# A change to a kernel

A Trainium2 kernel in raw Bass. Each change is traced through the code before it is run; then its result is given, and at the end why.

## The inputs

From the reference program:

~~~python
kernel_name = 'mk_flamingo_gated_d2_seqx_r2_3e72f8'
~~~

The reference program's inputs, by name, type and shape:

~~~text
x: float32 [2, 2048, 512]
ctx_1024: float32 [2, 154, 512]
mask_BxSxS2_ik0: int32 [2, 2048, 154]
g_xattn: float32 [2]
g_ffn: float32 [2]
L0_xattn_wq_w: float32 [512, 512]
L0_xattn_wk_w: float32 [512, 512]
L0_xattn_wv_w: float32 [512, 512]
L0_xattn_dense_w: float32 [512, 512]
L0_xattn_wq_b: float32 [512]
L0_xattn_wk_b: float32 [512]
L0_xattn_wv_b: float32 [512]
L0_xattn_dense_b: float32 [512]
L0_ffn_W1: float32 [512, 2048]
L0_ffn_b1: float32 [2048]
L0_ffn_W2: float32 [2048, 512]
L0_ffn_b2: float32 [512]
L1_xattn_Wq: float32 [512, 512]
L1_xattn_bq: float32 [512]
L1_xattn_Wk: float32 [512, 512]
L1_xattn_bk: float32 [512]
L1_xattn_Wv: float32 [512, 512]
L1_xattn_bv: float32 [512]
L1_xattn_qn_scale: float32 [512]
L1_xattn_qn_bias: float32 [512]
L1_xattn_kn_scale: float32 [512]
L1_xattn_kn_bias: float32 [512]
L1_xattn_vn_scale: float32 [512]
L1_xattn_vn_bias: float32 [512]
L1_xattn_Wo: float32 [512, 512]
L1_xattn_bo: float32 [512]
L1_ffn_w1: float32 [512, 2048]
L1_ffn_b1: float32 [2048]
L1_ffn_w2: float32 [2048, 512]
L1_ffn_b2: float32 [512]
~~~

## The kernel

This version passes the check below. Parts that the changes do not touch are left out, as marked.

~~~python
import concourse.bass as bass
from concourse import mybir
from concourse.alu_op_type import AluOpType as ALU
from contextlib import ExitStack
from dataclasses import dataclass
import math
import numpy as np
DT = mybir.dt
F32, F32R, BF16, F16, I32 = DT.float32, DT.float32r, DT.bfloat16, DT.float16, DT.int32
ACT = mybir.ActivationFunctionType
AX = mybir.AxisListType
B, S, D = 2, 2048, 512
KEYS, HEADS, DH = 154, 16, 32
INNER = 2048
P = 128
KT = D // P
MT = INNER // P
GH = P // DH
CHUNK = 512
QT = CHUNK // P
CPB = S // CHUNK
NCH = B * CPB
TAIL = KEYS - P
SLOT = 32
KPAD = P + SLOT
BIG = float(2.0 ** 100)
LN_EPS, HEAD_LN_EPS = 1e-5, 1e-6
ROUND_256 = float(1.5 * 2 ** 15)
ROUND_4 = float(1.5 * 2 ** 21)
HALF_STEP = 0.125
# ... lines 31 to 36 stand in the diff
MASKS = BD_AT + 19712
SMALL = MASKS + 3712
KEYS_AT = 29 * T2
MIDDLE = 42 * T2
LATE = 67 * T2
LAST = 95 * T2
ODD = 103 * T2
def hi_lo_matmul(nc, out, lhs, rhs, first, last):
    passes = ((0, 0), (0, 1), (1, 0))
    for n, (a, b) in enumerate(passes):
        done = nc.tensor.matmul(out, lhs[a], rhs[b], start=first and n == 0,
                                stop=last and n == len(passes) - 1)
    return done
@dataclass
class Keys:
# ... lines 52 to 59 stand in the diff
    def __init__(self, nc, ctx, prefix):
        self.nc, self.ctx, self.prefix, self.sems = nc, ctx, prefix, []
        ctx.callback(self.end)
# ... lines 63 to 72 left out
class Place:
    def __init__(self, nc, prefix):
        self.nc, self.prefix = nc, prefix
    def at(self, name, offset, shape, dt=F32):
        with ExitStack() as skip:
            if offset:
                skip.enter_context(self.nc.sbuf_tensor(f"{self.prefix}_{name}_skip", [P, offset // 4], F32))
            return skip.enter_context(self.nc.sbuf_tensor(f"{self.prefix}_{name}", shape, dt))
    def small(self, offset, group):
        room = [offset]
        def place(name, shape):
            tensor = self.at(f"{group}_{name}", room[0], shape)
            room[0] += -(-4 * math.prod(shape[1:]) // 32) * 32
            assert room[0] <= KEYS_AT
            return tensor
        return place
def constants_phase(nc, ident, ident_bf, gates, ident_dram, gates_dram):
    with ExitStack() as ctx:
# ... lines 91 to 98 left out
        def _(act):
            act.wait_ge(loaded, 32)
            nc.scalar.activation(gates[:, :], gates[:, :], ACT.Tanh).then_inc(cast, 1)
            nc.scalar.activation(ident_bf[:, :], ident[:, :], ACT.Copy).then_inc(cast, 1)
class Front:
    def __init__(self, nc, ctx, pre, w, given):
# ... lines 105 to 107 left out
        base = dict(ctx=MIDDLE + 13 * T2, wk=KEYS_AT, wv=LAST, wq=0, wd=LAST)
        self.hi, self.lo, self.raw = ({x: place.at(f"{x}_{y}", o + T8 * i, [P, KT * D], dt)
                                       for x, o in base.items()}
                                      for i, y, dt in ((0, "hi", F32R), (1, "lo", F32R), (1, "raw", F32)))
# ... lines 112 to 119 left out
    def pair(self, name):
        return self.hi[name], self.lo[name]
    def after(self, name, half=-1):
# ... lines 123 to 128 left out
    def round_hi(self, act, name):
        x = name.rstrip("01")
        act.wait_ge(self.loaded[name], 16)
        for a, b in self.parts[name]:
            self.nc.scalar.activation(self.hi[x][:, a:b], self.raw[x][:, a:b], ACT.Copy).then_inc(self.s_hi, 1)
    def take_lo(self, dve, name):
        x = name.rstrip("01")
        for i, (a, b) in enumerate(self.parts[name]):
            dve.wait_ge(self.s_hi, self.after(name, i))
            self.nc.vector.tensor_tensor(self.lo[x][:, a:b], self.raw[x][:, a:b],
                                         self.hi[x][:, a:b].bitcast(F32), ALU.subtract).then_inc(self.s_lo, 1)
def layer_phase(nc, pre, w, ident, ident_bf, gate, gate_f, norm, place, x_in, front, ahead, src,
                mid, dst):
    with ExitStack() as ctx:
        n = Named(nc, ctx, pre + "lay")
        at = place.at
# ... lines 145 to 152 stand in the diff
        ctx_v = [x[:, :].rearrange("p (b k c) -> p b k c", b=B, k=KT) for x in ctx_v]
        k_nat = at("k_nat", MIDDLE + 21 * T2, [P, 2 * B, D])
        v_nat = at("v_nat", LATE + 6 * T8, [P, B, D])
        kv_rows = at("kv_rows", LATE + 6 * T8 + 2 * T2, [P, 2, D])
        v_rows = at("v_rows", LATE + 3 * T8, [P, 2, D])
        k_all = at("k_all", LATE + 4 * T8, [P, B, KT, KPAD])
        pick_raw = at("pick_raw", MIDDLE + T2, [P, 2 * KT, P])
        qT0 = None if norm else [at(f"qT0_{x}", EARLY + i * T8, [P, KT, CHUNK], F32R)
                                 for i, x in enumerate(("hi", "lo"))]
        if norm:
            qn = at("qn", EARLY, [P, QT, D])
            mask_main = at("mask_main", EARLY + 4 * T2, [P, QT, CHUNK], BF16)
            mask_tail = at("mask_tail", MIDDLE + 4 * T2, [P, CHUNK], BF16)
# ... lines 166 to 170 left out
        maxes = at("maxes", MIDDLE, [P, QT, P])
        pick = at("pick", MIDDLE + T2, [P, 2 * KT, P], F32R)
        negT = at("negT", MIDDLE + 3 * T2, [P, CHUNK], F32R)
        qT1 = [at(f"qT1_{x}", MIDDLE + 5 * T2 + i * T8, [P, KT, CHUNK], F32R)
               for i, x in enumerate(("hi", "lo"))]
        p_main = at("p_main", MIDDLE + 13 * T2, [P, 2, GH, CHUNK])
        p_tail = at("p_tail", MIDDLE + 21 * T2, [P, KT, CHUNK])
        xT = [at(f"xT_{x}", LATE + i * T8, [P, KT, CHUNK], F32R) for i, x in enumerate(("hi", "lo"))]
# ... lines 179 to 185 left out
        e_main = at("e_main", ODD, [P, KT, DH])
        e_tail = at("e_tail", ODD + 512, [P, DH])
        rs = at("rs", ODD + 640, [P, KT, QT, GH])
        LAG, HB, AB = 3, 4, 3
        tile_at = [0, T8] + [KEYS_AT + T8 * i for i in range(3)] + [MIDDLE + T2 + T8 * i for i in range(5)]
        tile_at += [LATE + T8 * i for i in range(4)] + [LAST + T8 * i for i in range(2)]
        tw_hi = [at(f"tw{m}_hi", o, [P, 2, D], F32R) for m, o in enumerate(tile_at)]
        tw_lo = [at(f"tw{m}_lo", o + 2 * T2, [P, 2, D], F32R) for m, o in enumerate(tile_at)]
        tw_raw = [at(f"tw{m}_raw", o + 2 * T2, [P, 2, D]) for m, o in enumerate(tile_at)]
        full = [at(f"full{i}", EARLY + T2 * i, [P, CHUNK]) for i in range(2)]
        h_at = [EARLY + (2 + 2 * i) * T2 for i in range(2)] + [MIDDLE + (21 + 2 * i) * T2 for i in range(2)]
        h = [[at(f"h{i}_{x}", o + T2 * k, [P, CHUNK], F32R) for i, o in enumerate(h_at)]
             for k, x in enumerate(("hi", "lo"))]
        xTf = [at(f"xTf_{x}", EARLY + 10 * T2 + T8 * i, [P, KT, CHUNK], F32R)
               for i, x in enumerate(("hi", "lo"))]
        out_bias = at("out_bias", KEYS_AT + 3 * T8, [P, D])
        if norm:
            grid = [at(f"grid{i}", EARLY + (6 + i) * T2, [P, CHUNK]) for i in range(2)]
            at_grid = [at(f"at_grid{i}", o, [P, CHUNK]) for i, o in enumerate(
                (EARLY + 8 * T2, EARLY + 9 * T2, EARLY + 19 * T2))]
            at_next = [at(f"at_next{i}", o, [P, CHUNK]) for i, o in enumerate((EARLY + 18 * T2, MIDDLE))]
# ... lines 207 to 210 left out
        hold, gather = small("hold", [P, 1]), small("gather", [P, HEADS])
# ... lines 212 to 220 left out
        bank = [n.ps(f"bank{i}", [P, 512]) for i in range(2)]
        score = n.ps("score", [P, GH, 512])
        values = n.ps("values", [P, 512])
        sums = n.ps("sums", [P, 512])
# ... lines 225 to 227 left out
        kv_zeroed, kv_ps, kv_bias = n.sem("kv_zeroed"), n.sem("kv_ps"), n.sem("kv_bias")
        kv_st, kv_agg, kv_eps, kv_rs = (n.sem(s) for s in ("kv_st", "kv_agg", "kv_eps", "kv_rs"))
        k_col_done, k_norm, kT_ps, k_out = (n.sem(s) for s in ("k_col_done", "k_norm", "kT_ps", "k_out"))
        k_hi, bd_done, k_lo = n.sem("k_hi"), n.sem("bd_done"), n.sem("k_lo")
        v_scaled, v_ready, v_placed = n.sem("v_scaled"), n.sem("v_ready"), n.sem("v_placed")
        consts_in, x_loaded, mask_loaded = n.sem("consts_in"), n.sem("x_loaded"), n.sem("mask_loaded")
        xg_loaded, last_loaded = n.sem("xg_loaded"), n.sem("last_loaded")
        zeroed, ones_set = n.sem("zeroed"), n.sem("ones_set")
# ... lines 236 to 247 left out
        score_ps, exp_done = n.sem("score_ps"), n.sem("exp_done")
# ... lines 249 to 271 left out
        src_v, mid_v, dst_v = (x.rearrange("(c q p) n -> c p q n", q=QT, p=P) for x in (src, mid, dst))
        w1_v = w["w1"].rearrange("(k p) (m c) -> m p k c", p=P, c=P)
        w2_v = w["w2"].rearrange("(m p) n -> m p n", p=P)
# ... lines 275 to 280 stand in the diff
        kT_bank = lambda b, t: score[:, 2 + t // 2, :] if b == 0 else (values if t < 2 else sums)[:, :]
        @block.sync
        def _(sp):
# ... lines 284 to 303 left out
                        sp.wait_ge(maskT_done, g - 1)
                    sp.dma_start(maskT_in[:, g % 2, :], w["maskT"][it, i]).then_inc(maskT_in_sem[g % 2], 16)
            def load_residual(i):
# ... lines 307 to 313 stand in the diff
                sp.dma_start(x_in[:, :, :], src_v[last]).then_inc(last_loaded, 16)
            def store(i):
                if i < NCH:
# ... lines 317 to 349 left out
            sp.dma_start(pick_raw[:, :, :], w["pick"]).then_inc(consts_in, 16)
            sp.dma_start(e_main[:, :, :], w["e_main"]).then_inc(consts_in, 16)
            sp.dma_start(e_tail[:, :], w["e_tail"]).then_inc(consts_in, 16)
            sp.dma_start(gather[:, :], w["gather"]).then_inc(consts_in, 16)
# ... lines 354 to 367 left out
            sp.wait_ge(kv_ps, 8)
# ... lines 369 to 401 left out
            for i in range(NCH, 2 * NCH):
                if i + 2 < 2 * NCH or (ahead and i + 2 == 2 * NCH):
                    load(i + 2)
                if ahead and i == 2 * NCH - 1:
                    for name, done in (("wq", 2), ("wk", 4), ("ctx0", 10), ("ctx1", 10)):
                        sp.wait_ge(h_used, MT * last + done)
# ... lines 408 to 420 left out
        def _(pool):
# ... lines 422 to 424 left out
            nc.gpsimd.memset(keys.v_tail[:, :, :, :], 0.0).then_inc(kv_zeroed, 1)
            nc.gpsimd.memset(keys.bd[:, :, :, :, :].bitcast(F32), 0.0).then_inc(kv_zeroed, 1)
            nc.gpsimd.memset(maxes[:, :, :], 0.0).then_inc(zeroed, 1)
            if norm:
                nc.gpsimd.memset(grid_bias[:, 0:1], -ROUND_4).then_inc(zeroed, 1)
                nc.gpsimd.memset(grid_bias[:, 1:2], 0.25 - ROUND_4).then_inc(zeroed, 1)
                nc.gpsimd.memset(grid_bias[:, 2:3], TO_GRID).then_inc(zeroed, 1)
# ... lines 432 to 438 stand in the diff
                    .then_inc(k_col_done, 1)
            def rstd_of(it, mv_done, eps_done, done, m, r, e):
                pool.wait_ge(mv_done, QT * it + QT)
                nc.gpsimd.tensor_tensor(r[:, :], m[:, :, 1], e, ALU.add).then_inc(eps_done, 1)
                pool.wait_ge(eps_done, it + 1)
                nc.gpsimd.tensor_tensor(r[:, :], r[:, :], minus_half[:, :], ALU.pow)\
                    .then_inc(done, 1)
# ... lines 446 to 449 left out
            def add_bias(i, rows):
# ... lines 451 to 454 left out
                to = x_in if i == last else xg
                nc.gpsimd.tensor_tensor(to[:, :, :], to[:, :, :],
                                        rows[:, :].unsqueeze(1).broadcast_to([P, QT, D]),
                                        ALU.add).then_inc(xg_done, 1)
            def widen(it, ts):
                pool.wait_ge(recip_done, it + 1)
                for t in ts:
                    if KT * it + t >= RB:
                        pool.wait_ge(rT_ps, KT * it + t - RB + 1)
                    nc.gpsimd.tensor_copy(
                        r_wide[:, t % RB, :, :].rearrange("p q (j d) -> p (q j) d", j=GH),
                        rs[:, t, :, :].rearrange("p q j -> p (q j)").unsqueeze(2)
                        .broadcast_to([P, QT * GH, DH])).then_inc(widened, 1)
            def weights_lo(m):
                for i in range(2):
                    pool.wait_ge(w_hi, 2 * m + i + 1)
                    nc.gpsimd.tensor_tensor(tw_lo[m][:, i, :], tw_raw[m][:, i, :],
                                            tw_hi[m][:, i, :].bitcast(F32), ALU.subtract)\
# ... lines 473 to 480 left out
            if not given:
                x_rstd_of(0)
# ... lines 483 to 491 stand in the diff
            x_rstd_of(1)
            if norm:
# ... lines 494 to 526 left out
        def _(act):
            def pick_front():
                act.wait_ge(consts_in, n_consts)
                for k in range(2):
                    nc.scalar.activation(pick[:, k * KT:(k + 1) * KT, :],
                                         pick_raw[:, k * KT:(k + 1) * KT, :], ACT.Copy)\
                        .then_inc(pick_done, 1)
            def k_out_of(b):
                if norm:
                    act.wait_ge(k_col_done, 1)
                for t in range(KT):
                    act.wait_ge(kT_ps, b * KT + t // 2 * 2 + 2)
                    src = kT_bank(b, t)[:, (t % 2) * 256:(t % 2) * 256 + KPAD]
                    if norm:
                        nc.scalar.activation(k_all[:, b, t, :], src, ACT.Identity,
                                             scale=k_col[:, 0, t:t + 1],
                                             bias=k_col[:, 1, t:t + 1]).then_inc(k_out, 1)
                    else:
                        nc.scalar.activation(k_all[:, b, t, :], src, ACT.Copy,
                                             scale=float(DH) ** -0.5).then_inc(k_out, 1)
            def k_hi_of(b):
# ... lines 548 to 569 stand in the diff
                for k in ks:
                    act.wait_ge(xT_ps, KT * i + k + 1)
                    nc.scalar.activation((xT if i < NCH else xTf)[0][:, k, :],
                                         (bank if i <= NCH else tr)[k % 2][:, :], ACT.Copy)\
# ... lines 574 to 579 left out
            def q_front_norm(it, ts):
                for t in ts:
# ... lines 582 to 586 left out
                    nc.scalar.activation(qT1[0][:, t, :], q_raw[:, t, :], ACT.Copy)\
                        .then_inc(q_hi, 1)
            def neg_front(it):
                act.wait_ge(neg_ps, it + 1)
                nc.scalar.activation(negT[:, :], sums[:, :], ACT.Copy, scale=-1.0)\
                    .then_inc(neg_done, 1)
            def exps_tail(it):
                for t in range(KT):
                    act.wait_ge(score_ps, NS * it + t + 1)
                    if it:
                        act.wait_ge(p_used, KT * (it - 1) + t + 1)
                    nc.scalar.activation(p_tail[:, t, :], score[:, t, :], ACT.Exp).then_inc(exp_done, 1)
            def exps_main(it, t):
                if KT * it + t >= 2:
                    act.wait_ge(p_used, KT * it + t - 1)
                for j in range(GH):
                    act.wait_ge(score_ps, NS * it + KT + GH * t + j + 1)
                    nc.scalar.activation(p_main[:, t % 2, j, :], score[:, j, :], ACT.Exp)\
                        .then_inc(exp_done, 1)
            def c_evict(it, t):
# ... lines 607 to 609 left out
                nc.scalar.activation(c_sb[:, it % 2, t, :], values[:, :], ACT.Copy).then_inc(c_out, 1)
            def s_evict(it):
                act.wait_ge(p_used, KT * it + KT)
# ... lines 613 to 619 stand in the diff
                    act.wait_ge(c_normed, KT * it + t + 1)
                    nc.scalar.activation(cT[0][:, t, :], c_sb[:, it % 2, t, :], ACT.Copy)\
                        .then_inc(cT_hi, 1)
            def weights_hi(m):
                for i, ready in enumerate((w1_in, w2_in)):
                    act.wait_ge(ready[m % WB], 16 * (m // WB + 1))
                    nc.scalar.activation(tw_hi[m][:, i, :], tw_raw[m][:, i, :], ACT.Copy)\
                        .then_inc(w_hi, 1)
            def relu_hi(u):
# ... lines 629 to 636 left out
                nc.scalar.activation(h[0][u % HB][:, :], full[u % 2][:, :], ACT.Copy)\
# ... lines 638 to 777 left out
        def _(dve):
# ... lines 779 to 792 left out
            def mask_front(it):
                dve.wait_ge(mask_loaded, 16 * it + 16)
                if it:
                    dve.wait_ge(max_ps, NM * it)
                nc.vector.tensor_scalar(mask_add[:, :, :], mask_in[:, :, :], 0, -BIG,
                                        ALU.is_equal, ALU.mult).then_inc(mask_done, 1)
            def maskT_front(it, i):
                g = PIECES * it + i
                dve.wait_ge(maskT_in_sem[g % 2], 16 * (g // 2) + 16)
                if it:
                    dve.wait_ge(score_ps, NS * it if i else NS * (it - 1) + KT)
                nc.vector.tensor_scalar(mask_main[:, i - 1, :] if i else mask_tail[:, :],
                                        maskT_in[:, g % 2, :], 0, -BIG, ALU.is_equal,
                                        ALU.mult).then_inc(maskT_done, 1)
            def xT_front(i, ks=range(KT)):
                to, ps = (xT if i < NCH else xTf), (bank if i <= NCH else tr)
# ... lines 809 to 813 left out
            def q_front(it, ts):
                for t in ts:
                    hi, lo = qT_of(it)
                    dve.wait_ge(q_hi, KT * it + t + 1)
                    nc.vector.scalar_tensor_tensor(lo[:, t, :], bank[t % 2][:, :],
                                                   q_col[:, 1, t:t + 1],
                                                   hi[:, t, :].bitcast(F32), ALU.add,
                                                   ALU.subtract).then_inc(q_lo, 1)
# ... lines 822 to 839 left out
            def qT_front(it, ts):
                for t in ts:
                    dve.wait_ge(q_hi, KT * it + t + 1)
                    nc.vector.tensor_tensor(qT1[1][:, t, :], q_raw[:, t, :],
                                            qT1[0][:, t, :].bitcast(F32), ALU.subtract)\
                        .then_inc(q_lo, 1)
            def max_of(it, m):
                t, q = m // QT, m % QT
                dve.wait_ge(max_ps, NM * it + m + 1)
                heads = score[:, 2 * (m % 2):2 * (m % 2) + 2, 0:2 * KEYS]\
                    .rearrange("p a (h k) -> p a h k", h=2)
                to = maxes[:, q, :].rearrange("p (j c) -> p j c", c=DH)[:, :, t]
                nc.vector.tensor_reduce(to, heads, AX.X, ALU.max).then_inc(max_done, 1)
# ... lines 853 to 861 left out
            def lo_of(it, t):
                dve.wait_ge(cT_hi, KT * it + t + 1)
                nc.vector.tensor_tensor(cT[1][:, t, :], c_sb[:, it % 2, t, :],
                                        cT[0][:, t, :].bitcast(F32), ALU.subtract).then_inc(cT_lo, 1)
# ... lines 866 to 870 left out
            def y_back(it, q):
# ... lines 872 to 874 left out
                to = (x_in if it == last else xg)[:, q, :]
                nc.vector.scalar_tensor_tensor(to, bank[q % 2][:, :], gate, to, ALU.mult, ALU.add).then_inc(y_done, 1)
            def weights_lo_late(m):
                for i in range(2):
                    dve.wait_ge(w_hi, 2 * m + i + 1)
                    nc.vector.tensor_tensor(tw_lo[m][:, i, :], tw_raw[m][:, i, :],
                                            tw_hi[m][:, i, :].bitcast(F32), ALU.subtract)\
                        .then_inc(w_lo_late, 1)
            def relu_lo(u):
                dve.wait_ge(h_hi, u + 1)
                nc.vector.tensor_tensor(h[1][u % HB][:, :], full[u % 2][:, :],
                                        h[0][u % HB][:, :].bitcast(F32), ALU.subtract)\
# ... lines 887 to 894 left out
            def gelu_parts(u):
                s = u % 2
                dve.wait_ge(gridded, u + 1)
                nc.vector.scalar_tensor_tensor(full[s][:, :], grid[s][:, :], ROUND_256 - ROUND_4,
                                               full[s][:, :], ALU.add, ALU.subtract)\
                    .then_inc(dist, 1)
                dve.wait_ge(ends, 2 * (u + 1))
                nc.vector.tensor_tensor(at_next[s][:, :], at_next[s][:, :], at_grid[u % AB][:, :],
                                        ALU.subtract).then_inc(slope, 1)
# ... lines 904 to 917 left out
            def rounded_lo(u):
                dve.wait_ge(h_hi, u + 1)
                nc.vector.scalar_tensor_tensor(h[1][u % HB][:, :], at_grid[u % AB][:, :], -ROUND_256,
                                               h[0][u % HB][:, :].bitcast(F32), ALU.add,
                                               ALU.subtract).then_inc(h_lo, 1)
            def y_plain(f):
# ... lines 924 to 926 left out
                for q in range(QT):
                    if f == last:
                        dve.wait_ge(h_row, q + 1)
                    nc.vector.scalar_tensor_tensor(xg[:, q, :], score[:, q, :], gate_f, xg[:, q, :],
                                                   ALU.mult, ALU.add).then_inc(yf_done, 1)
            def y_add_bias(f):
# ... lines 933 to 936 left out
                for q in range(QT):
                    nc.vector.tensor_tensor(y_at[:, q, :], score[:, q, :], out_bias[:, :], ALU.add)\
                        .then_inc(y_bias, 1)
            def y_rounded(f, q):
                dve.wait_ge(y_bias, QT * f + q + 1)
                nc.vector.tensor_scalar(y_at[:, q, :], y_at[:, q, :], ROUND_256, ROUND_256, ALU.add,
                                        ALU.subtract).then_inc(y_round, 1)
# ... lines 944 to 948 left out
            def kv_evict(u):
# ... lines 950 to 953 left out
                dve.wait_ge(kv_ps, u + 1)
# ... lines 955 to 961 left out
            def k_normalise(u):
                dve.wait_ge(kv_rs, u + 1)
                nc.vector.tensor_scalar(k_nat[:, u, :], k_nat[:, u, :], kv_mv[:, u, 0:1],
                                        kv_rstd[:, u:u + 1], ALU.subtract, ALU.mult).then_inc(k_norm, 1)
            def v_normalise(i):
# ... lines 967 to 969 left out
                nc.vector.scalar_tensor_tensor(kv_to(u), kv_to(u), kv_mv[:, u, 0:1], v_rows[:, 0, :],
                                               ALU.subtract, ALU.mult).then_inc(v_scaled, 1)
                dve.wait_ge(v_scaled, i + 1)
# ... lines 973 to 984 stand in the diff
            if given:
                kv_evict(0)
# ... lines 987 to 1003 left out
            if norm:
                for u in range(4):
                    k_normalise(u)
                mask_front(0)
                maskT_front(0, 0)
                maskT_front(0, 1)
# ... lines 1010 to 1015 left out
                maskT_front(0, 2)
                kv_evict(4)
                maskT_front(0, 3)
                kv_evict(5)
                qT_front(0, range(KT))
            else:
                q_front(0, (0, 1))
                norm_stats(1)
# ... lines 1024 to 1030 stand in the diff
                if not norm:
                    if m in (4, 8, 12, 15):
                        kv_evict({4: 4, 8: 5, 12: 6, 15: 7}[m])
                    if m == 2:
                        k_lo_of(0)
                else:
                    if m == 1:
                        k_lo_of(0)
                    if m == 2:
                        maskT_front(0, 4)
# ... lines 1041 to 1044 left out
            for it in range(last):
# ... lines 1046 to 1055 left out
                    if not norm and half[0] == 0:
                        norm_stats(it + 2)
                if norm:
# ... lines 1059 to 1066 stand in the diff
                    c_back(it - 1, (0, 1))
                elif norm:
# ... lines 1069 to 1074 stand in the diff
                    c_back(it - 1, (2, 3))
                else:
# ... lines 1077 to 1086 stand in the diff
                    y_back(it - 1, 3)
            xT_front(NCH)
            recip_of(last - 1)
# ... lines 1090 to 1155 left out
            if norm:
# ... lines 1157 to 1161 left out
                for q in range(QT + 1):
                    if q < QT:
                        dve.wait_ge(h_row, q + 1)
                        nc.vector.tensor_tensor(y_at[:, q, :], score[:, q, :], out_bias[:, :], ALU.add)\
# ... lines 1166 to 1174 left out
        def _(pe):
            q_free = q_filled if norm else q_lo
            def xT_front(i, ks):
                if i >= made:
                    pe.wait_ge(x_norm, QT * (i - made) + QT)
                to = bank if i <= NCH else tr
                for k in ks:
# ... lines 1182 to 1196 left out
                    for q in range(QT):
                        done = nc.tensor.transpose(to[k % 2][:, q * P:(q + 1) * P],
                                                   x_in[:, q, k * P:(k + 1) * P], ident[:, :])
                    done.then_inc(xT_ps, 1)
            def kv_part(u, k):
# ... lines 1202 to 1212 left out
                done = hi_lo_matmul(nc, kv_bank(u), lhs, rhs, k == 0, k == KT - 1)
                if k == KT - 1:
                    done.then_inc(kv_ps, 1)
            def kT_front(b):
# ... lines 1217 to 1219 left out
                for t in range(KT):
                    to, at = kT_bank(b, t), (t % 2) * 256
                    nc.tensor.transpose(to[:, at:at + P], k_nat[:, 2 * b, t * P:(t + 1) * P], ident[:, :])
                    nc.tensor.transpose(to[:, at + P:at + KPAD],
                                        k_nat[0:SLOT, 2 * b + 1, t * P:(t + 1) * P],
                                        ident[0:SLOT, 0:SLOT]).then_inc(kT_ps, 1)
            def q_front(it, ts):
# ... lines 1227 to 1229 left out
                for t in ts:
                    if t >= 2:
                        pe.wait_ge(q_row if norm else q_lo, KT * it + t - 1)
                    for k in range(KT):
# ... lines 1234 to 1239 left out
                        done = hi_lo_matmul(nc, bank[t % 2][:, :], lhs, rhs, k == 0, k == KT - 1)
                    done.then_inc(q_ps, 1)
            def qT_front(it, ts):
                pe.wait_ge(q_norm, QT * it + QT)
                for t in ts:
                    if t >= 2:
                        pe.wait_ge(q_filled, KT * it + t - 1)
                    if it >= 2:
                        pe.wait_ge(c_normed, KT * (it - 2) + t + 1)
                    for q in range(QT):
                        done = nc.tensor.transpose(bank[t % 2][:, q * P:(q + 1) * P],
                                                   qn[:, q, t * P:(t + 1) * P], ident[:, :])
                    done.then_inc(qT_ps, 1)
            def max_of(it, m):
# ... lines 1254 to 1264 left out
                if m == 0 and it % CPB == 0:
                    pe.wait_ge(bd_done, 2 * GH * (b + 1))
                for a in range(2):
                    to = score[:, 2 * (m % 2) + a, 0:2 * KEYS].rearrange("p (h k) -> p h k", h=2)
                    if norm:
                        nc.tensor.matmul(to, ident_bf[:, :], mask_add[:, q, :].unsqueeze(1)
                                         .broadcast_to([P, 2, KEYS]), start=True, stop=False)
                    done = nc.tensor.matmul(to, qT_of(it)[0][:, t, q * P:(q + 1) * P],
                                            keys.bd[:, b, t, 2 * a:2 * a + 2, :],
                                            start=not norm, stop=True)
                done.then_inc(max_ps, 1)
            def neg_front(it):
# ... lines 1277 to 1281 left out
                for q in range(QT):
                    done = nc.tensor.transpose(sums[:, q * P:(q + 1) * P], maxes[:, q, :], ident[:, :])
                done.then_inc(neg_ps, 1)
            def scores_tail(it):
                b = it // CPB
# ... lines 1287 to 1296 stand in the diff
                        for c in range(GH):
                            nc.tensor.matmul(score[own_rows[c], t, :], ident_bf[own_rows[t], own_rows[t]],
                                             mask_tail[own_rows[t], :], start=False, stop=False,
                                             skip_group_check=True)
            def scores_tail_max(it):
                pe.wait_ge(neg_done, it + 1)
# ... lines 1303 to 1310 stand in the diff
                q2 = qT_of(it)
                k2 = (keys.hi, keys.lo)
                for i, (a, c) in enumerate(((0, 0), (0, 1), (1, 0))):
                    for j in range(GH):
                        if i == 0:
                            pe.wait_ge(exp_done, NS * it + GH * t + j + 1)
                        nc.tensor.matmul(score[:, j, :], k2[a][rows[j], b, t, 0:P], q2[c][rows[j], t, :],
                                         start=i == 0, stop=False)
                if norm:
                    if t == 0:
                        pe.wait_ge(maskT_done, PIECES * it + PIECES)
                    for j in range(GH):
                        for c in range(GH):
                            nc.tensor.matmul(score[own_rows[c], j, :], ident_bf[rows[j], rows[j]],
                                             mask_main[rows[j], c, :], start=False, stop=False,
                                             skip_group_check=True)
                for j in range(GH):
                    nc.tensor.matmul(score[:, j, :], pick[rows[j], t, :], negT[rows[j], :],
                                     start=False, stop=True).then_inc(score_ps, 1)
            def values_of(it, t):
                b = it // CPB
                pe.wait_ge(exp_done, NS * it + KT + GH * (t + 1))
                if KT * it + t:
                    pe.wait_ge(c_out, KT * it + t)
# ... lines 1335 to 1341 stand in the diff
                                     start=True, stop=False, skip_group_check=True)
                for j in range(GH):
                    head = GH * t + j
                    done = nc.tensor.matmul(values[DH * j:DH * (j + 1), :],
                                            keys.v_main[:, b, DH * head:DH * (head + 1)],
                                            p_main[:, t % 2, j, :], start=False, stop=True,
                                            skip_group_check=True)
                done.then_inc(c_ps, 1)
                if t == 0 and it:
                    pe.wait_ge(recip_done, it)
                for j in range(GH):
                    done = nc.tensor.matmul(sums[DH * j:DH * (j + 1), :], e_main[:, t, :],
                                            p_main[:, t % 2, j, :], start=t == 0,
                                            stop=t == KT - 1, skip_group_check=True)
                if t == 0:
                    for g in range(KT):
                        done = nc.tensor.matmul(sums[DH * g:DH * (g + 1), :], e_tail[:, :],
                                                p_tail[:, g, :], start=False, stop=False,
                                                skip_group_check=True)
                done.then_inc(p_used, 1)
            def sums_front(it):
# ... lines 1363 to 1365 left out
                for q in range(QT):
                    done = nc.tensor.matmul(sums[:, q * HEADS:(q + 1) * HEADS],
                                            s_sb[:, q * P:(q + 1) * P], gather[:, :],
                                            start=True, stop=True)
                done.then_inc(sT_ps, 1)
            def recips(it, ts):
                for t in ts:
# ... lines 1373 to 1383 left out
                    for q in range(QT):
                        done = nc.tensor.transpose(bank[t % 2][:, q * P:(q + 1) * P],
                                                   r_wide[:, t % RB, q, :],
                                                   ident[:, :])
                    done.then_inc(rT_ps, 1)
            def y_back(it, i):
# ... lines 1390 to 1398 left out
                done = hi_lo_matmul(nc, bank[q % 2][:, :], [x[:, k, q * P:(q + 1) * P] for x in cT],
                                    [x[:, k * D:(k + 1) * D] for x in wd], k == 0, k == KT - 1)
                if k == KT - 1:
                    done.then_inc(y_ps, 1)
            def first_product(u):
# ... lines 1404 to 1415 left out
                for k in range(KT):
                    if m == 0 and f:
                        pe.wait_ge(xT_lo, KT * (NCH + f) + k + 1)
                    done = hi_lo_matmul(nc, hid[u % 2][:, :],
                                        [x[m][:, 0, k * P:(k + 1) * P] for x in (tw_hi, tw_lo)],
                                        [x[:, k, :] for x in xTf], k == 0, k == KT - 1)
                done.then_inc(h_ps, 1)
            def second_product(u):
# ... lines 1424 to 1427 left out
                for q in range(QT):
                    if m == 0 and f:
                        pe.wait_ge(y_bias if norm else yf_done, QT * (f - 1) + q + 1)
                    done = hi_lo_matmul(nc, score[:, q, :],
                                        [x[u % HB][:, q * P:(q + 1) * P] for x in h],
                                        [x[m][:, 1, :] for x in (tw_hi, tw_lo)], m == 0, m == MT - 1)
                    if u == MT * NCH - 1:
                        done.then_inc(h_row, 1)
                if u < MT * NCH - 1:
                    done.then_inc(h_used, 1)
# ... lines 1438 to 1442 left out
            for b in range(B):
                kT_front(b)
            q_front(0, (2, 3))
            if norm:
# ... lines 1447 to 1449 left out
                qT_front(0, range(KT))
# ... lines 1451 to 1456 left out
            for it in range(NCH):
# ... lines 1458 to 1484 left out
                if more and norm:
                    qT_front(it + 1, (0, 1))
# ... lines 1487 to 1489 left out
                if more:
                    for m in range(NM):
                        max_of(it + 1, m)
                        if m == 1:
                            values_of(it, 3)
                            if norm:
                                qT_front(it + 1, (2, 3))
# ... lines 1497 to 1528 left out
def flamingo_kernel(nc, d, out):
    with ExitStack() as ctx:
        sb = lambda name, shape, dt=F32: ctx.enter_context(nc.sbuf_tensor(name, shape, dt))
        ident, ident_bf = sb("ident", [P, P]), sb("ident_bf", [P, P], BF16)
        gates = sb("gates", [P, 4])
        streams = [nc.dram_tensor(f"stream{i}", [B * S, D], F32).ap() for i in range(3)]
        constants_phase(nc, ident, ident_bf, gates, d["ident"], d["gates"])
        x_in = Place(nc, "both").at("x_in", LATE + 5 * T8, [P, QT, D])
        ws, fronts = [], []
        for layer in range(2):
            pre = f"l{layer}_"
            w = {k[3:]: v for k, v in d.items() if k.startswith(pre)}
            ws.append(w | {k: d[k] for k in ("ctxT", "pick", "e_main", "e_tail", "gather", "mask", "maskT")})
            fronts.append(Front(nc, ctx, pre, ws[layer], given=layer == 1))
        stream = d["x"]
        for layer in range(2):
            pre = f"l{layer}_"
            to = streams[2] if layer == 0 else out
            layer_phase(nc, pre, ws[layer], ident, ident_bf, gates[:, layer:layer + 1],
                        gates[:, 2 + layer:3 + layer], layer == 1, Place(nc, pre + "at"), x_in,
                        fronts[layer], None if layer else fronts[1], stream, streams[layer], to)
            stream = to
def kernel(**inputs):
# ... lines 1552 to 1557 left out
    d = {"x": a["x"].reshape(B * S, D), "ident": np.eye(P, dtype=f32)}
    d["gates"] = rows(np.concatenate([a["g_xattn"], a["g_ffn"]]))
    c = a["ctx_1024"].transpose(0, 2, 1)
    ctxT = np.zeros((B, D, 2 * P), f32)
    ctxT[:, :, :P] = c[:, :, :P]
    for j in range(GH):
        ctxT[:, :, P + SLOT * j:P + SLOT * j + TAIL] = c[:, :, P:]
# ... lines 1565 to 1569 left out
    for j in range(GH):
        maskT[:, 0, SLOT * j:SLOT * j + TAIL] = mt[:, P:]
        for c in range(GH):
            maskT[:, 1 + c, DH * j:DH * (j + 1)] = mt[:, DH * c:DH * (c + 1)]
    d["maskT"] = maskT
    pick = np.zeros((P, 2 * KT, P), f32)
    e_main = np.zeros((P, KT, DH), f32)
    e_tail = np.zeros((P, DH), f32)
    gather = np.zeros((P, HEADS), f32)
    for t in range(KT):
        e_main[:, t, t] = 1.0
# ... lines 1581 to 1590 stand in the diff
    for layer, names in enumerate((("wq_w", "wk_w", "wv_w", "dense_w", "wq_b", "wk_b", "wv_b", "dense_b"),
                                   ("Wq", "Wk", "Wv", "Wo", "bq", "bk", "bv", "bo"))):
        wq, wk, wv, wd, bq, bk, bv, bd = (a[f"L{layer}_xattn_{x}"] for x in names)
# ... lines 1594 to 1613 left out
    out = nc.dram_tensor("out", [B * S, D], F32, kind="ExternalOutput").ap()
    flamingo_kernel(nc, aps, out)
    r = run_bass_kernel_spmd(nc, [{f"in_{k}": np.ascontiguousarray(v) for k, v in d.items()}], core_ids=[0])
    return r.results[0]["out"].reshape(B, S, D)
~~~

## The check

Each version is built for the chip and then run in the instruction-level simulator with its race detector on. The run must end, and the outputs must be finite and agree with the reference within bounds. A version can fail by a data race, a semaphore race, a deadlock, NaN or inf, wrong values, a read of memory that it has not written, or a refusal by the build. The simulator fills memory that was never written with NaN and refuses most reads of bytes that still belong to an earlier tile.

## Change 1, to the kernel above

~~~diff
--- before.py
+++ after.py
@@ -31,6 +31,7 @@
 ROUND_IN = ROUND_256 + HALF_STEP
 TO_GRID = ROUND_4 - ROUND_IN - HALF_STEP
 ONES_COL = 31
+VT_RUNS = ((0, 0, 1), (0, 1, 3), (1, 0, 2), (1, 2, 1), (1, 3, 1), (2, 0, 3), (2, 3, 1), (3, 0, 4))
 T2, T8 = 2048, 8192
 EARLY = 8 * T2
 BD_AT = 17 * T2
@@ -52,8 +53,7 @@
     hi: object
     lo: object
     bd: object
-    tail_hi: object
-    tail_lo: object
+    tail: object
     v_main: object
     v_tail: object
 class Named:
@@ -145,8 +145,7 @@
         keys = Keys(at("k_hi", KEYS_AT, [P, B, KT, KPAD], F32R),
                     at("k_lo", KEYS_AT + 5120, [P, B, KT, KPAD], F32R),
                     at("k_bd", BD_AT, [P, B, KT, GH, KEYS], F32R),
-                    at("k_tail_hi", KEYS_AT + 10240, [P, B, KT, GH, SLOT], F32R),
-                    at("k_tail_lo", KEYS_AT + 14336, [P, B, KT, GH, SLOT], F32R),
+                    at("k_tail", KEYS_AT + 10240, [P, B, KT, SLOT]),
                     at("v_main", KEYS_AT + 18432, [P, B, D]),
                     at("v_tail", KEYS_AT + 22528, [P, B, KT, P]))
         ctx_v, wk_s, wv_s, wq, wd = (front.pair(x) for x in ("ctx", "wk", "wv", "wq", "wd"))
@@ -275,6 +274,7 @@
         n_consts = 128 if norm else 112
         n_zero = 9 if norm else 4
         own_rows = [slice(DH * j, DH * (j + 1)) for j in range(GH)]
+        slot = lambda t, j: own_rows[(j + t) % GH]
         kv_bank = lambda u: score[:, u, :] if u < 4 else (values, sums, bank[0], bank[1])[u - 4][:, :]
         kv_to = lambda u: (k_nat[:, u, :] if u < 4 else
                            (keys.v_main if u % 2 == 0 else v_nat)[:, (u - 4) // 2, :])
@@ -307,7 +307,7 @@
                 if i:
                     sp.wait_ge(stored, 16 * (i if i != NCH else last))
                 else:
-                    sp.wait_ge(v_placed, GH * B)
+                    sp.wait_ge(v_placed, len(VT_RUNS) * B)
                 sp.dma_start(xg[:, :, :], src_v[i] if i < NCH else mid_v[i - NCH]).then_inc(xg_loaded, 16)
             def load_last_residual():
                 sp.wait_ge(xT_ps, KT * (NCH + 1))
@@ -432,7 +432,8 @@
                 nc.gpsimd.memset(grid_bias[:, 3:4], ROUND_256).then_inc(zeroed, 1)
                 nc.gpsimd.memset(grid_bias[:, 4:5], -ROUND_256).then_inc(zeroed, 1)
             pool.wait_ge(zeroed, n_zero)
-            nc.gpsimd.memset(maxes[:, :, ONES_COL:ONES_COL + 1], -1.0).then_inc(ones_set, 1)
+            nc.gpsimd.memset(maxes[:, :, :].rearrange("p q (j c) -> p q j c", c=DH)
+                             [:, :, :, ONES_COL:ONES_COL + 1], -1.0).then_inc(ones_set, 1)
             if norm:
                 pool.wait_ge(k_rows_in, 48)
                 nc.gpsimd.tensor_scalar(k_col[:, :, :], k_col[:, :, :], float(DH) ** -0.5, None, ALU.mult)\
@@ -483,9 +484,6 @@
             if norm:
                 for u in range(4):
                     kv_rstd_of(u)
-            pool.wait_ge(kv_ps, 4)
-            nc.gpsimd.memset(keys.tail_hi[:, :, :, :, :].bitcast(F32), 0.0).then_inc(kv_zeroed, 1)
-            nc.gpsimd.memset(keys.tail_lo[:, :, :, :, :].bitcast(F32), 0.0).then_inc(kv_zeroed, 1)
             pool.wait_ge(consts_in, n_consts)
             nc.gpsimd.tensor_scalar(gate_bias[:, :], gate_bias[:, :], gate, None, ALU.mult)\
                 .then_inc(gate_bias_done, 1)
@@ -548,22 +546,28 @@
                 act.wait_ge(k_out, KT * b + KT)
                 nc.scalar.activation(keys.hi[:, b, :, :], k_all[:, b, :, :], ACT.Copy).then_inc(k_hi, 1)
             def k_bd_of(b, js):
-                act.wait_ge(kv_zeroed, 4)
+                act.wait_ge(kv_zeroed, 2)
                 act.wait_ge(k_out, KT * b + KT)
                 for j in js:
                     nc.scalar.activation(keys.bd[own_rows[j], b, :, j, :], k_all[own_rows[j], b, :, 0:KEYS],
                                          ACT.Copy).then_inc(bd_done, 1)
-                    nc.scalar.activation(keys.tail_hi[own_rows[j], b, :, j, :],
+                    nc.scalar.activation(keys.tail[own_rows[j], b, :, :],
                                          k_all[own_rows[j], b, :, P:KPAD], ACT.Copy).then_inc(bd_done, 1)
             def v_tail_of(b):
                 if norm:
                     act.wait_ge(v_ready, 2 * b + 2)
                 else:
                     act.wait_ge(kv_bias, 4 + 2 * b + 2)
-                for j in range(GH):
-                    v = v_nat[own_rows[j], b, :].rearrange("p (t g d) -> p t g d", t=KT, g=GH)
-                    nc.scalar.activation(keys.v_tail[own_rows[j], b, :, DH * j:DH * (j + 1)], v[:, :, j, :],
-                                         ACT.Copy).then_inc(v_placed, 1)
+                for r, t, n in VT_RUNS:
+                    a = P * t + DH * ((r - t) % GH)
+                    if n == 1:
+                        to = keys.v_tail[own_rows[r], b, t, a - P * t:a - P * t + DH]
+                        v = v_nat[own_rows[r], b, a:a + DH]
+                    else:
+                        to, v = (x.rearrange("p (n c) -> p n c", n=n)[:, :, 0:DH] for x in (
+                            keys.v_tail[own_rows[r], b].rearrange("p t c -> p (t c)")[:, a:a + (P - DH) * n],
+                            v_nat[own_rows[r], b, a:a + (P - DH) * n]))
+                    nc.scalar.activation(to, v, ACT.Copy).then_inc(v_placed, 1)
             def xT_front(i, ks):
                 if i > NCH:
                     act.wait_ge(h_ps, MT * (i - NCH))
@@ -613,7 +617,8 @@
                 if it:
                     act.wait_ge(sT_ps, it)
                 else:
-                    act.wait_ge(k_lo, (GH + 1) * B)
+                    act.wait_ge(k_lo, B)
+                    act.wait_ge(bd_done, 2 * GH * B)
                 nc.scalar.activation(s_sb[:, :], sums[:, :], ACT.Copy).then_inc(s_out, 1)
             def cT_back(it, ts):
                 for t in ts:
@@ -973,12 +978,6 @@
                 nc.vector.scalar_tensor_tensor(kv_to(u), kv_to(u), kv_rstd[:, u:u + 1], v_rows[:, 1, :],
                                                ALU.mult, ALU.add).then_inc(v_ready, 1)
             def k_lo_of(b):
-                for j in range(GH):
-                    dve.wait_ge(bd_done, 2 * GH * b + 2 * j + 2)
-                    nc.vector.tensor_tensor(keys.tail_lo[own_rows[j], b, :, j, :],
-                                            k_all[own_rows[j], b, :, P:KPAD],
-                                            keys.tail_hi[own_rows[j], b, :, j, :].bitcast(F32),
-                                            ALU.subtract).then_inc(k_lo, 1)
                 dve.wait_ge(k_hi, b + 1)
                 nc.vector.tensor_tensor(keys.lo[:, b, :, :], k_all[:, b, :, :],
                                         keys.hi[:, b, :, :].bitcast(F32), ALU.subtract).then_inc(k_lo, 1)
@@ -1024,7 +1023,7 @@
                 q_front(0, (2,))
                 norm_apply(1)
                 q_front(0, (3,))
-            dve.wait_ge(kv_zeroed, 4)
+            dve.wait_ge(kv_zeroed, 2)
             dve.wait_ge(ones_set, 1)
             for m in range(NM):
                 max_of(0, m)
@@ -1059,8 +1058,6 @@
                     q_norm_stats(it + 1)
                     norm_stats(it + 2)
                     q_norm_apply(it + 1)
-                    mask_front(it + 1)
-                    maskT_front(it + 1, 0)
                 else:
                     norm_apply(it + 2)
                 if it:
@@ -1069,6 +1066,8 @@
                     v_normalise(2)
                     v_normalise(3)
                 if norm:
+                    mask_front(it + 1)
+                    maskT_front(it + 1, 0)
                     norm_apply(it + 2)
                     qT_front(it + 1, (0, 1))
                 if it:
@@ -1077,10 +1076,10 @@
                     front.take_lo(dve, "wd")
                 for m in range(NM):
                     max_of(it + 1, m)
-                    if m == 1 and norm:
-                        qT_front(it + 1, (2, 3))
-                    if m in (3, 5, 10, 13) and norm:
-                        maskT_front(it + 1, {3: 1, 5: 2, 10: 3, 13: 4}[m])
+                    if m in (2, 3) and norm:
+                        qT_front(it + 1, (m,))
+                    if m in (4, 6, 10, 13) and norm:
+                        maskT_front(it + 1, {4: 1, 6: 2, 10: 3, 13: 4}[m])
                     if it and m in (7, 11, 14):
                         y_back(it - 1, (m - 6) // 4)
                 if it:
@@ -1287,10 +1286,14 @@
                 hi, lo = qT_of(it)
                 pe.wait_ge(q_lo, KT * it + KT)
                 if it % CPB == 0:
-                    pe.wait_ge(k_lo, (GH + 1) * (b + 1))
-                for t in range(KT):
-                    kt = [x[:, b, t].rearrange("p j k -> p (j k)") for x in (keys.tail_hi, keys.tail_lo)]
-                    hi_lo_matmul(nc, score[:, t, :], kt, [hi[:, t, :], lo[:, t, :]], True, False)
+                    pe.wait_ge(bd_done, 2 * GH * (b + 1))
+                    pe.wait_ge(k_lo, b + 1)
+                for i, qx in enumerate((hi, lo)):
+                    for t in range(KT):
+                        for j in range(GH):
+                            nc.tensor.matmul(score[slot(t, j), t, :], keys.tail[own_rows[j], b, t, :],
+                                             qx[own_rows[j], t, :].bitcast(F32), start=i == 0, stop=False,
+                                             skip_group_check=True)
                 if norm:
                     pe.wait_ge(maskT_done, PIECES * it + 1)
                     for t in range(KT):
@@ -1303,8 +1306,11 @@
                 if it == 0:
                     pe.wait_ge(pick_done, 2)
                 for t in range(KT):
-                    nc.tensor.matmul(score[:, t, :], pick[:, KT + t, :], negT[:, :], start=False,
-                                     stop=True).then_inc(score_ps, 1)
+                    for j in range(GH):
+                        done = nc.tensor.matmul(score[slot(t, j), t, :], pick[own_rows[j], KT + t, slot(t, j)].bitcast(F32),
+                                                negT[own_rows[j], :].bitcast(F32), start=False, stop=True,
+                                                skip_group_check=True)
+                    done.then_inc(score_ps, 1)
             def scores_main(it, t):
                 b = it // CPB
                 rows = [slice(DH * j, DH * (j + 1)) for j in range(GH)]
@@ -1335,7 +1341,7 @@
                 else:
                     pe.wait_ge(kv_bias, 8)
                 if t == 0 and it % CPB == 0:
-                    pe.wait_ge(v_placed, GH * (b + 1))
+                    pe.wait_ge(v_placed, len(VT_RUNS) * (b + 1))
                 for j in range(GH):
                     own = slice(DH * j, DH * (j + 1))
                     nc.tensor.matmul(values[own, :], keys.v_tail[:, b, t, own], p_tail[:, t, :],
@@ -1581,10 +1587,11 @@
         for j in range(GH):
             own = slice(DH * j, DH * (j + 1))
             pick[DH * j + t, t, :] = 1.0
-            pick[DH * j + t, KT + t, own] = 1.0
-            pick[ONES_COL, KT + t, DH * j + TAIL:DH * (j + 1)] = -BIG
+            at = DH * ((j + t) % GH)
+            pick[DH * j + t, KT + t, at:at + DH] = 1.0
+            pick[DH * j + ONES_COL, KT + t, at + TAIL:at + DH] = -BIG
             gather[DH * j + t, GH * t + j] = 1.0
-            gather[DH * t + KT + j, GH * t + j] = 1.0
+            gather[DH * t + KT + (j + t) % GH, GH * t + j] = 1.0
     for j in range(GH):
         e_tail[DH * j:DH * (j + 1), KT + j] = 1.0
     d |= {"pick": pick, "e_main": e_main, "e_tail": e_tail, "gather": gather}
~~~

### Trace

1. The diff, hunk by hunk.
- `VT_RUNS`: eight (r, t, n) triples.
- `Keys`: `tail_hi`/`tail_lo` (4096 bytes each) become `tail`, fp32 [P, 2, 4, 32], 1024 bytes at KEYS_AT + 10240.
- `slot(t, j)` = own_rows[(j + t) % 4].
- SP residual load: `v_placed` target 8 becomes 16.
- Pool: the -1 column of `maxes` becomes columns 31, 63, 95, 127. The two tail memsets go, with `pool.wait_ge(kv_ps, 4)`.
- ACT: `kv_zeroed` 4 becomes 2, the tail copy has a new target, `v_tail_of` uses runs, and `s_evict` waits for `k_lo` B plus `bd_done` 16.
- DVE: `k_lo_of` shrinks to one subtract, mask work moves, and `qT_front` and `maskT_front` change their m.
- PE: tail scores and the tail pick become 32x32 tiles, with new waits.
- Host: `pick` and `gather`.

2. Layout of tail scores. `keys.tail[own_rows[j], b, t, :]` is 32 dims of head 4t+j against 32 key slots, and `qx[own_rows[j], t, :]` holds the same 32 dims of q. The output is quadrant (j+t)%4 of bank t. For t=1 the heads j=0..3 go to quadrants 1, 2, 3, 0; for t=3 to 3, 0, 1, 2. Each quadrant is hit once, so no row of `score[:, t, :]` is left unwritten. `p_tail` then has head j of group t in rows 32((j+t)%4).

3. Do the consumers follow the rotation? Sums: `e_tail` puts the sum over slot s of group g in row 32g+4+s, and `gather[DH * t + KT + (j + t) % GH, GH * t + j]` takes it to head 4t+j. For t=2, j=3 that is slot 1, row 64+4+1, column 11: correct. The mask is the same in all four slots (`maskT[:, 0, SLOT*j:...]`), so rotation leaves it right.

4. Values. Row group r at t must carry head j=(r-t)%4 in columns 32j. `a = P*t + DH*((r-t)%GH)`, and a step of 96 goes to t+1, j-1.
- r=0: t=0 j=0 alone; t=1..3 j=3,2,1, a=224, end 224+288=512.
- r=1: t=0,1 a=32, end 224; t=2 a=352 and t=3 a=448 alone. A run of two from 352 would end at 544, past the row, and the table splits it.
- r=2: three from a=64, end 352; t=3 a=480 alone.
- r=3: four from a=96, end 480.
All 16 (r, t) pairs appear once, and no run leaves its 512-element row. The rearranged views have shape [32, n, 32] on both sides. The remaining bytes are zero from the `v_tail` memset.

5. Counts. There are eight copies per b, so 16 in all: `len(VT_RUNS) * B` and `* (b + 1)` match. `bd_done` still gains two per j, 8 per b. `k_lo` gains one per b, and the waits are `b + 1` and `B`. `kv_zeroed` now has two increments in the printed code, and both printed waits ask for 2. Further waits on these names in lines left out cannot be checked.

6. Bytes of `tail`: they lie over `wk` lo/raw (KEYS_AT + 8192 to 16384). The removed Pool wait guarded a memset there; what guards the ACT copy now? `act.wait_ge(k_out, KT * b + KT)`: `k_out` follows `kT_ps`, and the transposes for b=0 write score banks 2 and 3, which held K products 2 and 3. These must be out before. PE matmuls complete in program order, so `wk` has been read. `tail` needs no zeroing: every row group j is written for all 4 t and 32 columns before `pe.wait_ge(bd_done, 2 * GH * (b + 1))`.

7. `k_all` reuse: `s_evict` overwrites `s_sb`, and it formerly waited for 10 `k_lo`. Readers of `k_all` are `k_hi`, bd, tail and the DVE subtract. The first feeds the last, and the two new waits cover all. In `k_lo_of`, `k_hi` b+1 implies `k_out` for that b, so the source is written.

8. The -1 columns. The memset comes after `zeroed` reaches n_zero. `max_of` writes only columns 32j+t with t<4, so 32j+31 survives. After transpose and scale -1, negT row 32j+31 is +1. The pick block adds -max of head (t, j) from row 32j+t, and -2^100 to rows at+26..at+31 from row 32j+31. In `scores_main`, pick[32j+31, t] is zero, so the ones do not leak there. The slice of `pick` is 32x32 at [own_rows[j], KT+t, slot], and both operands are cast to F32.

9. PSUM flags. The first pass has start=True for every (t, j). The Trainium skill's PSUM page says the clear covers the bank times only the quadrants written, so each start clears its own quadrant, and the i=1 pass, mask and pick add onto it. No start comes later.

10. Do different row tiles collide in one bank? Neighbours j and j+1 use row tiles j, j+1 in bank t, but other quadrants. The vendor sentence quoted there forbids different row tiles per bank, while the page's measured collision is for one bank and quadrant; different quadrants of one bank were measured clean for pairs of engines. For a fixed (t, j) the row tile is the same in passes i=0, i=1 and pick. The mask uses row tile t in all quadrants of bank t. For bank 3, twelve mask matmuls into banks 0 to 2 stand between the last tail matmul and it, and row tiles 0, 1 and 2 were reused meanwhile. For bank 0, twelve tail matmuls stand between. Some risk remains, with a strict bank rule.

11. Legality: K=32, M=32, N=512, fp32, row and column starts 0/32/64/96. bf16 mask matmuls already use those tile pairs, and fp32 with N=512 is in `e_main`. Reading F32R storage as F32 only uses bits already written.

12. Moved DVE work. `mask_front(it+1)` waits for `max_ps` NM*(it+1), already reached. It now follows `c_back(it-1, (0, 1))`, or `v_normalise(2)`, `(3)` for it=0; these take no mask. The PE needs `mask_done` only at `max_of(it+1, 0)`, after its part of `c_back`. `maskT_front(it+1, 0)` waits for score_ps NS*it+KT, issued before.

13. `qT_front` for t=2 and 3 now follows `max_of` m=2 and 3. DVE waits for `max_ps` of m=2, which PE issues after its transposes 2 and 3; those wait for `q_filled`, not `q_lo`. `qT_front` on DVE increments only `q_lo`, first needed in full by `scores_tail(it+1)` as printed. No cycle is seen. maskT pieces at m=4, 6, 10, 13: the SP load of piece 4 needs pieces up to 2 done, at m=6, before `y_back` at m=7. The SP order itself is left out.

14. Weighing. Layout, counts, coverage and order close on printed lines. The riskiest new access is the fp32 tile write `score[slot(t, j), t, :]`, closed by the rotation giving each quadrant of a bank one row tile. What remains open is a hidden wait with an old count, or a bank rule stricter than bank times quadrant. The forecast is a pass.

Verdict before the run: it passes the check (chance of passing: 80 in 100).

### Result

The version failed with a data race.

~~~text
PsumBankConflict: PSUM bank conflict (core 0): PE WRITE(l1_lay_score) and the earlier PE WRITE(l1_lay_score) both use PSUM bank 2, partitions 32-63, and nothing orders them: the earlier instruction is PE instruction #6254 and engine PE is only synchronized with PE instructions through #6224. PSUM collision: two Tensor Engine matmuls from different row tiles (stationary operands at SBUF partitions 32 and 0, tiling mode 32x32) write the same PSUM bank quadrant (partitions 32-63 and 32-63) without ordering. The PE array runs different row tiles of one tiling mode concurrently; on trn2 this is NRT error 1004 (PSUM_COLLISION) at 4 or more fp32 columns per matmul and silently wrong sums at 1-2 columns.
Prior Instruction I-17433 :  PE Matmult out=[dt.float32@l1_lay_score_set+65536:[[2048, 32], [1, 512]]] in=[dt.float32@l1_at_qT1_lo_set+65536:[[2048, 32], [1, 512]], dt.float32@l1_at_k_tail_set+8192:[[256, 32], [1, 32]]] start_tensor_calc=False stop_tensor_calc=False tile_size=(32, 32) tile_position=(32, 32) 
Current Instruction I-17450 :  PE Matmult out=[dt.float32@l1_lay_score_set+65536:[[2048, 32], [1, 512]]] in=[dt.bfloat16@l1_at_mask_tail_set:[[512, 32], [1, 512]], dt.bfloat16@ident_bf_set:[[128, 32], [1, 32]]] start_tensor_calc=False stop_tensor_calc=False tile_size=(32, 32) tile_position=(0, 32) 
~~~

## Trying a fix

Both writes hit `score[own_rows[1], 0, :]`: offset 65536 is 32 rows of 2048 elements, and physical bank 2 holds t=0. I-17433 is the tail matmul i=1, t=0, j=1, with row tile 32. I-17450 is the mask matmul t=0, c=1, with row tile 0, because it reads `own_rows[t]`. Step 10 lets intervening matmuls stand for order, but they are no wait. The change set this off by splitting the old 128-row tail product into row tiles j at `slot(t, j)`; the mask lines stayed. For each t only one quadrant agrees, and `pick` returns to tile j afterwards. A repair must give each bank quadrant one row tile. Moving the mask suffices, since `maskT` fills all four slots alike and it needs no wait. `scores_main` already keeps tile j throughout bank j.

~~~diff
--- before.py
+++ after.py
@@ -1299,6 +1299,6 @@
                     for t in range(KT):
                         for c in range(GH):
-                            nc.tensor.matmul(score[own_rows[c], t, :], ident_bf[own_rows[t], own_rows[t]],
-                                             mask_tail[own_rows[t], :], start=False, stop=False,
+                            nc.tensor.matmul(score[slot(t, c), t, :], ident_bf[own_rows[c], own_rows[c]],
+                                             mask_tail[own_rows[c], :], start=False, stop=False,
                                              skip_group_check=True)
             def scores_tail_max(it):
~~~

Tail, mask and pick now all reach `score[slot(t, j), t, :]` from row tile j, so no quadrant changes its row tile between them. Every quadrant still gets one mask addition, and no count or space changes. The mask value relies on the four slots being alike, including the left-out initial fill. The main risk is a second fault in the second layer that this stop hid, such as a wait in left-out lines; a pass is likely. Chance of passing: 85 in 100.

The patched version passed the check.

The pass bears out the cause: with row tile j for product, mask and pick, the report is gone and no later fault appeared; the patched version was not run on a chip. The patch cures the fault and adds no wait. The sentence in the try that a repair must give each bank quadrant one row tile is too strict: a real wait that orders the writes of the different row tiles would also meet the rule. It gives up neither an overlap nor any part of the change. That the four slots are alike rests partly on the left-out initial fill of `maskT`, as the forecast says; the values passed.

## Why change 1 failed

The rule, from the message and the Trainium skill's PSUM page: two TensorE writes from different row tiles of one tiling mode must not meet unordered in one bank × quadrant. Before the change the tail product had all 128 contraction rows, so it was not a 32x32 tile of another row. On a chip the run could end in an error if the two writes overlap in time: the page measured error 1004 at 4 or more fp32 columns.

The trace in hindsight. Step 10 asked the right question and closed it wrongly. It wrote that "The mask uses row tile t in all quadrants of bank t", which differs from row tile j wherever j is not t, then set the mask aside because of the matmuls that stand between. The PSUM page leaves the ordering of row tiles to software, and the wait `pe.wait_ge(maskT_done, PIECES * it + 1)` concerns DVE. Listing (row tile, quadrant, bank) for t=0, c=1 in both loops would have shown the clash.

Step 10's "For a fixed (t, j) the row tile is the same in passes i=0, i=1 and pick" is right, but step 14 widened it to "each quadrant of a bank one row tile", which step 10's mask sentence contradicts. Step 14 also put the risk on a rule stricter than bank times quadrant; the plain rule was enough. The patched version makes step 14's sentence true for the mask as well.

To carry over. When a full-height matmul is split into 32-row tiles, list row tile, bank and quadrant of every matmul that accumulates into the same PSUM, unchanged ones included; writes from two row tiles of one tiling mode to one bank × quadrant need a real wait or an explicit drain between them, since matmuls issued in between do not order them.
